# Gated cross-attention, quantised feed-forward, warping-path mixing and gated expert feed-forward

A Trainium2 kernel in raw Bass, and a series of changes to it. Each change is traced through the code, then its result is given.

The kernel runs one hand-synchronised instruction stream per engine, and named semaphores order all work between the streams. After attention and a requantised feed-forward, it writes squared-distance roots to DRAM and reads them back with the batch on 32 partitions for a row-by-row minimum-path recurrence on the Vector engine. The 128 rows go in five chunks through the two halves of `rring`; SP copies each chunk into `r9` on 128 partitions, and the `MIN`, `DIAG`, `LEFT`, `SCAN` and `CUT` stages of one chunk are interleaved with the row steps of the next. SP and Activation copy the resulting steps into `kb`, and a backtrack loop over 128 rows turns them into path ends, from which masks and a mixed residual follow. A normalisation, a threshold search over the gate logits and eight split-precision experts finish the output.

## The inputs

The reference program's inputs, by name, type and shape:

~~~text
x: float32 [32, 128, 128]
ctx_1024: float32 [32, 128, 128]
g_xattn: float32 [2]
g_ffn: float32 [2]
L0_xattn_ifgate_w: float32 [16, 384]
L0_xattn_ifgate_b: float32 [16]
L0_xattn_outnorm_w: float32 [128]
L0_ffn_W1: float32 [512, 128]
L0_ffn_b1: float32 [512]
L0_ffn_W2: float32 [128, 512]
L0_ffn_b2: float32 [128]
L1_ffn_gate_weight: float32 [8, 128]
L1_ffn_w1: float32 [8, 512, 128]
L1_ffn_b1: float32 [8, 512]
L1_ffn_w2: float32 [8, 128, 512]
L1_ffn_b2: float32 [8, 128]
~~~

## The kernel

This version passes the check below. Parts that the changes do not touch are left out, as marked.

~~~python
from contextlib import ExitStack
import concourse.bass as bass
import concourse.mybir as mybir
F32 = mybir.dt.float32
BF16 = mybir.dt.bfloat16
I32 = mybir.dt.int32
U32 = mybir.dt.uint32
ALU = mybir.AluOpType
ACT = mybir.ActivationFunctionType
AX = mybir.AxisListType.X
P = 128
B = 32
D = 128
NH, DH = 8, 16
HID = 512
NC = HID // P
E = 8
G4 = B // 4
TOK = B * P
KTH = 4 * 128 * 6
MAGIC = 12582912.0
BIG = 1e30
LN_EPS, NORM_EPS, BACKEND_EPS = 1e-5, 1e-6, 5e-5
GATE_CAP = 15.0
VW = DH + 1
RC = 32
CHUNKS = [(0, 32), (32, 32), (64, 32), (96, 16), (112, 16)]
NRC = len(CHUNKS)
R9 = 5 * 16
MIN, DIAG, LEFT, SCAN, CUT = range(5)
PLACE_0 = 9
BACK = [sum(5 * rows // 4 for _, rows in CHUNKS[:c]) for c in range(NRC)]
LEFT_DONE = [BACK[c] + 3 * CHUNKS[c][1] // 4 for c in range(NRC - 1)] + [BACK[-1] + 3]
CUT_DONE = [BACK[c] + 5 * CHUNKS[c][1] // 4 for c in range(NRC - 1)] + [BACK[-1] + 6 + CHUNKS[-1][1] // 4]
SHIFT = [31] + [29 - 2 * n for n in range(15)] + [0]
ROUNDS = len(SHIFT)
NS = 2
RW = P + 1
def program(nc, x, ctx_, g_x, g_f, if_w, if_b, on_w, a_w1, a_b1, a_w2, a_b2, gate_w, m_w1, m_b1, m_w2, m_b2, out):
    with ExitStack() as stack:
        def sb(name, shape, dt=F32):
            return stack.enter_context(nc.sbuf_tensor(name, shape, dt))
        def sem(name):
            return stack.enter_context(nc.semaphore(name))
        def dram(name, shape, dt):
            return nc.dram_tensor(name, shape, dt)
# ... lines 47 to 50 left out
        A = sb("A", [P, 16384])
# ... lines 52 to 54 left out
        PS = stack.enter_context(nc.psum_tensor("PS", [P, 8, 512], F32))
# ... lines 56 to 145 left out
        w1q = slab2[:, 0:256].bitcast(BF16)
        w2q = slab2[:, 256:512].bitcast(BF16).rearrange("p (c d) -> p c d", c=NC)
        aa = sb("aa", [P, B])
        ee = sb("ee", [B, P + 4])
        rowm = sb("rowm", [B, P])
        pathm = Bm[:, 4096:8192].rearrange("p (b j) -> p b j", b=B)
        hmm = sb("hmm", [P, 2, B])
        selw = A[:, 16000:16384].bitcast(BF16).rearrange("p (k n) -> p k n", k=3)
        eT = sb("eT", [P, 2, B])
        ec = sb("ec", [P, B])
        aa_tmp = Bm[:, 10752:14848].rearrange("p (b d) -> p b d", b=B)
        wraw = slab[:, 0:1024].rearrange("p (s c) -> p s c", s=2)
        wcp = slab[:, 1024:2048].rearrange("p (s c) -> p s c", s=2)
        lg = A[:, 15360:15616].rearrange("p (b e) -> p b e", b=B)
        gts = A[:, 15616:15872].rearrange("p (b e) -> p b e", b=B)
        gtT = A[0:32, 15872:16128].rearrange("p (s t) -> p s t", s=2)
        sel = sb("sel", [P, 16])
        seli = sb("seli", [P, 16], U32)
        key, ones32, step = (seli[:, k:k + 1] for k in range(3))
# ... lines 165 to 168 left out
        S = {n: sem(n) for n in (
            "pool_step", "dve_step", "act_step",
            "consts_made", "small_in", "b2_in", "small_turned", "small_kept", "tg_in_ready", "tg_ready",
            "csq_done", "bn_done", "ln_sqrt", "ln_done", "q_turned", "c_turned", "q_kept", "k_kept",
            "gates_summed", "gates_biased", "gates_capped", "nlf_ready", "cumsum_done", "a_ready", "a_turned",
            "m_ready", "m_turned", "m_tok_ready", "expnm_ready", "parts_ready", "mblk_ready", "vaug_ready",
            "kslot_ready", "qslot_ready", "ld_ready", "sc_ready", "exp_done", "prod_done", "av_done", "o_kept",
            "gain_ready", "norm_step", "onto_step", "osq_done", "osum_done", "osqrt_done", "x2_ready",
            "mm_ready", "mm_turned", "mm_global", "mm_spread", "scale_ready", "x_scaled", "xq_ready",
            "xq_turned", "xqT_kept", "aw_in", "w_scaled", "wq_ready", "wq_turned", "wq_kept",
            "ffn1_done", "gelu_done", "h_scaled", "h_cut", "hq_ready", "b2_added", "ffn2_done", "ffn2_added",
            "x3T_turned", "x3T_kept", "dsum_done", "dsq_ready", "dist_ready", "d_out", "row_done", "rowm_done",
            "r9_in", "back_done", "k_made", "k_in",
            "track_done", "e_turned", "e_kept", "far_ready", "path_ready", "expanded", "expanded_added",
            "raw_turned", "raw_kept", "w_split",
            "x4_turned", "x4_kept", "x4_split", "logits_done", "count_ready", "count_all", "gates_ready", "late_added", "bias_added", "gb_kept",
            "gt_turned", "gt_kept", "gb_done", "gb_added", "h_ready", "h_gelu", "h_high", "h_low_even", "h_low_odd", "y_ready",
            "y_added", "stored")}
        x_in = [sem(f"x_in{c}") for c in range(4)]
        ctx_in = [sem(f"ctx_in{c}") for c in range(4)]
        d_in = [sem(f"d_in{c}") for c in range(2)]
        k_last = [sem(f"k_last{q}") for q in range(4)]
        raw_in = [sem(f"raw_in{c}") for c in range(2)]
        def bank(n, a=0, b=512):
            return PS[:, n, a:b]
        def bankb(n):
            return PS[:, n, 0:256].bitcast(BF16)
        def g4(ap, g):
            return ap[:, 4 * g:4 * g + 4]
        def four(ap):
            return ap.rearrange("p (k t) -> p k t", k=4)
        def rep(ap, n):
            return ap.unsqueeze(1).to_broadcast([ap.shape[0], n, ap.shape[1]])
        def heads(m):
            return oall[:, bass.ds(m * 4, 4), :].rearrange("p b (h w) -> p (b h) w", h=NH)
        def last(ap, n):
            return ap.unsqueeze(2).to_broadcast([ap.shape[0], ap.shape[1], n])
        def raw_load(pool, n):
            if n < E:
                dst, src = four(wraw[:, n % 2, :]), m_w1[n].rearrange("(c p) d -> p c d", c=NC)
            else:
                dst, src = wraw[:, n % 2, :], m_w2[n - E]
            pool.dma_start(dst, src).then_inc(raw_in[n % 2], 16)
        def steps_out(sp, c, parts=range(3, -1, -1)):
            first, rows = CHUNKS[c]
            h = rows // 4
            sp.wait_ge(S["back_done"], CUT_DONE[c])
            for q in parts:
                arrived = S["k_in"] if c < NRC - 1 else k_last[q]
                sp.dma_start(kb[0:B, first + h * q:first + h * q + h], ch_d[32 * q:32 * q + 32, 0:h]).then_inc(arrived, 16)
        def back(dve, c, stage, q0, q1):
            h = CHUNKS[c][1] // 4
            q = slice(q0, q1)
            end = c == NRC - 1
            def after(stage):
                dve.wait_ge(S["back_done"], BACK[c] + (stage if end else stage * h + q0) + 1)
            if stage == MIN:
                if q0 == 0:
                    dve.wait_ge(S["r9_in"], R9 * (c + 1))
                    if c >= 1:
                        dve.wait_ge(S["k_made"], c)
                ins = dve.tensor_tensor(ch_m[:, q], r9[:, q0:q1, 0:P], r9[:, q0:q1, 1:RW], ALU.min)
            elif stage == DIAG:
                ins = dve.tensor_tensor(ch_g[:, q], r9[:, q0:q1, 0:P], r9[:, q0:q1, 1:RW], ALU.is_le)
            elif stage == LEFT:
                after(MIN)
                ins = dve.tensor_tensor(ch_m[:, q], r9[:, q0 + 1:q1 + 1, 0:P], ch_m[:, q], ALU.is_ge)
            elif stage == SCAN:
                if not end:
                    dve.wait_ge(S["k_made"], c + 1)
                ks = ch_k[:, q].rearrange("p r j -> p (r j)")
                ins = dve.tensor_tensor_scan(ch_s[:, q, 1:RW].rearrange("p r j -> p (r j)"), ks, ks, 0.0, ALU.max, ALU.max)
            else:
                if end:
                    dve.wait_ge(S["back_done"], CUT_DONE[c] - 1)
                else:
                    after(SCAN)
                if c >= 1:
                    dve.wait_ge(S["k_in"], 64 * c)
                ins = dve.tensor_tensor(ch_d[:, q], ch_s[:, q, 1:RW], ch_s[:, q, 0:P], ALU.subtract)
            ins.then_inc(S["back_done"], 1)
        def back_part(dve, c, n):
            h = CHUNKS[c][1] // 4
            each = 1 if CHUNKS[c + 1][1] == RC else 2
            n -= PLACE_0
            first, wait = 3 * h // each, 3 * h // (1 + each)
            for k in range(each):
                if 0 <= n < first:
                    m = each * n + k
                elif first + wait <= n:
                    m = each * (n - wait) + k
                else:
# ... lines 261 to 265 left out
        def _(sp):
# ... lines 267 to 271 left out
            for c in range(4):
                sp.dma_start(xs[:, 8 * c:8 * c + 8], x[8 * c:8 * c + 8].rearrange("b t d -> t b d")).then_inc(x_in[c], 16)
                sp.dma_start(cs[:, 8 * c:8 * c + 8], ctx_[8 * c:8 * c + 8].rearrange("b t d -> t b d")).then_inc(ctx_in[c], 16)
                if c == 0:
                    for dst, src in small:
                        sp.dma_start(dst, src).then_inc(S["small_in"], 16)
            sp.wait_ge(S["consts_made"], 1)
            for k in range(4):
                sp.dma_start(b2blk[8 * k:8 * k + 8, k, :], m_b2).then_inc(S["b2_in"], 16)
            sp.wait_ge(S["q_turned"], G4)
            sp.dma_start(w1n.rearrange("p (c d) -> p c d", c=NC), a_w1.rearrange("(c p) d -> p c d", c=NC)).then_inc(S["aw_in"], 16)
            sp.dma_start(w2n, a_w2).then_inc(S["aw_in"], 16)
            for g in range(G4):
                sp.wait_ge(S["dist_ready"], g + 1)
                sp.dma_start(d_dram[4 * g:4 * g + 4].rearrange("b i j -> i b j"), g4(dist, g)).then_inc(S["d_out"], 16)
            sp.wait_ge(S["d_out"], 16 * G4)
            for c in range(2):
                sp.dma_start(dring[0:B, c], d_dram[:, RC * c:RC * c + RC]).then_inc(d_in[c], 16)
            for c, (first, rows) in enumerate(CHUNKS):
                if c >= 1:
                    sp.wait_ge(S["back_done"], LEFT_DONE[c - 1])
                h = rows // 4
                above = rring[0:B, (c - 1) % 2, CHUNKS[c - 1][1]] if c else rring[0:B, 0, 0]
                for q in range(4):
                    sp.wait_ge(S["row_done"], first + h * (q + 1))
                    if q == 0:
                        sp.dma_start(r9[0:B, 0], above).then_inc(S["r9_in"], 16)
                    lo = 0 if q else 1
                    sp.dma_start(r9[32 * q:32 * q + 32, lo:h + 1], rring[0:B, c % 2, h * q + lo:h * q + h + 1]).then_inc(S["r9_in"], 16)
                if c >= 1:
                    steps_out(sp, c - 1)
                if c < 2:
                    sp.dma_start(dring[0:B, c], d_dram[:, RC * (c + 2):RC * (c + 3)]).then_inc(d_in[c], 16)
            steps_out(sp, NRC - 1, (3, 1))
            for blk in range(2 * NS):
                sp.wait_ge(S["bias_added"], blk + 1)
                sp.dma_start(out[4 * blk:4 * blk + 4].rearrange("b t d -> t b d"), g4(xs, blk)).then_inc(S["stored"], 16)
            with sp.Fori(2 * NS, G4) as blk:
                sp.wait_ge(S["y_added"], blk * E + (E + 2))
                sp.dma_start(out[bass.ds(blk * 4, 4)].rearrange("b t d -> t b d"),
                             xs[:, bass.ds(blk * 4, 4)]).then_inc(S["stored"], 16)
            sp.wait_ge(S["stored"], 16 * G4)
        @block.gpsimd
        def _(pool):
            steps = [0]
            def link(ins):
                steps[0] += 1
                ins.then_inc(S["pool_step"], 1)
                pool.wait_ge(S["pool_step"], steps[0])
# ... lines 321 to 334 left out
            pool.affine_select(out=tri[:], in_=tri[:], compare_op=ALU.is_ge, fill=0.0, base=0, pattern=line, channel_multiplier=-1)
            pool.affine_select(out=neg[:], in_=neg[:], compare_op=ALU.is_ge, fill=-BIG, base=0, pattern=line, channel_multiplier=-1).then_inc(S["consts_made"], 1)
            for c in range(4):
                pool.wait_ge(ctx_in[c], 16)
# ... lines 339 to 343 left out
            def slot_keys(g, k):
                pool.wait_ge(S["sc_ready"], g * 8 + (2 * k + 2))
                pool.tensor_copy(kslot[:, k % 2, :], kT[:, bass.ds(g * 512 + k * P, P)]).then_inc(S["kslot_ready"], 1)
            def squares(m):
                pool.wait_ge(S["o_kept"], m * 8 + 10)
                o3 = heads(m)[:, :, 0:DH]
                pool.tensor_tensor(osq[:, bass.ds(m * 512, 512)].rearrange("p (m w) -> p m w", w=DH), o3, o3, ALU.mult).then_inc(S["osq_done"], 1)
            def chain(ins, m, i):
                ins.then_inc(S["onto_step"], 1)
                pool.wait_ge(S["onto_step"], m * 3 + i)
            def normed(m):
                pool.wait_ge(S["osum_done"], m + 1)
                t = osq[:, bass.ds(m * 512, 512)]
                f = fin[:, 1, bass.ds(m * 32, 32)]
                chain(pool.tensor_tensor(f, f, mhalf[:], ALU.pow), m, 1)
                chain(pool.tensor_tensor(t.rearrange("p (m w) -> p m w", w=DH), heads(m)[:, :, 0:DH], last(f, DH), ALU.mult), m, 2)
            def onto(m):
                t4 = four(osq[:, bass.ds(m * 512, 512)])
                chain(pool.tensor_tensor(t4, t4, rep(onw_b[:], 4), ALU.mult), m, 3)
                row = xs[:, bass.ds(m * 4, 4), :]
                pool.tensor_tensor(row, row, t4, ALU.add).then_inc(S["x2_ready"], 1)
# ... lines 365 to 369 left out
                slot_keys(g, 2)
                if g:
                    normed(g - 1)
                slot_keys(g, 3)
                if g:
                    onto(g - 1)
            pool.wait_ge(S["scale_ready"], 2)
            pool.wait_ge(S["ln_done"], 2 * G4)
            pool.tensor_tensor(xs[:], xs[:], rep(ab2_b[:], B), ALU.add).then_inc(S["b2_added"], 1)
            for nb in range(G4):
                w = slice(512 * nb, 512 * nb + 512)
                pool.wait_ge(S["h_cut"], nb + 1)
                pool.tensor_scalar(hq[:, :, w], hid[:, :, w], 1.0, -MAGIC, ALU.mult, ALU.add).then_inc(S["hq_ready"], 1)
            raw_load(pool, 0)
            raw_load(pool, 1)
            pool.wait_ge(S["dsum_done"], G4)
            for n in range(2 * E):
                wh, wl = (w1h, w1l) if n < E else (w2h, w2l)
                pool.wait_ge(S["raw_kept"], n + 1)
                if n + 2 < 2 * E:
                    raw_load(pool, n + 2)
                src = four(wcp[:, n % 2, :])
                link(pool.tensor_scalar(wh[:, n % E], src, 1.0, 0.0, ALU.mult, ALU.add))
                pool.tensor_tensor(wl[:, n % E], src, wh[:, n % E], ALU.subtract).then_inc(S["w_split"], 1)
            pool.memset(ch_s[:, :, 0:1], 0.0)
            for c in range(NRC - 1):
# ... lines 396 to 399 left out
            for g in range(G4):
                pool.wait_ge(S["x4_kept"], g + 1)
                w = slice(512 * g, 512 * g + 512)
                pool.tensor_tensor(x4l[:, w], x4f[:, g % 2, :], x4h[:, w], ALU.subtract).then_inc(S["x4_split"], 1)
            def low(blk, e, c):
                pool.wait_ge(S["h_high"], blk * (E * NC) + (e * NC + c + 1))
                pool.tensor_tensor(hl[:, e % 2, c, :], hf[:, c, :], hh[:, e % 2, c, :], ALU.subtract)\
                    .then_inc(S["h_low_even" if c % 2 == 0 else "h_low_odd"], 1)
            with pool.Fori(0, NS) as blk:
                for e in range(E):
# ... lines 410 to 416 left out
        def _(act):
            steps = [0]
            def link(ins):
                steps[0] += 1
                ins.then_inc(S["act_step"], 1)
                act.wait_ge(S["act_step"], steps[0])
            def ln(n):
                for h in range(2):
                    act.wait_ge(S["bn_done"], 2 * n + h + 1)
                    act.activation(lnt[:, 5, 16 * h:16 * h + 16], lnt[:, 4, 16 * h:16 * h + 16], ACT.Sqrt, bias=cst[:, 0:1]).then_inc(S["ln_sqrt"], 1)
            act.sem_inc(S["exp_done"], 2)
            act.sem_inc(S["o_kept"], 2)
# ... lines 429 to 441 left out
            link(act.activation(nlf, pre[:, :, NH:2 * NH], ACT.Exp, scale=-GATE_CAP))
            act.activation(nlf, nlf, ACT.Ln, bias=cst[:, 3:4]).then_inc(S["nlf_ready"], 1)
            act.wait_ge(S["m_tok_ready"], 1)
            act.activation(expnm[:], expnm[:], ACT.Exp).then_inc(S["expnm_ready"], 1)
            act.wait_ge(S["scale_ready"], 1)
            act.activation(wtmp[:, 0:HID], w1n, ACT.Identity, scale=qs[:, 2:3], bias=cst[:, 2:3])
            act.activation(wtmp[:, HID:2 * HID], w2n, ACT.Identity, scale=qs[:, 3:4], bias=cst[:, 2:3]).then_inc(S["w_scaled"], 1)
            with act.Fori(0, G4) as g:
                def keep(m):
                    act.wait_ge(S["av_done"], g * 8 + (m + 3))
                    o = 2 * VW * (m % 2)
                    own = PS[:, 6 + m % 2, o:o + 4 * 7 * VW].rearrange("p (j w) -> p j w", j=4)[:, :, 0:VW]
                    act.activation(oall[:, bass.ds(g * 4 + m // 2, 1), 4 * VW * (m % 2):4 * VW * (m % 2) + 4 * VW]
                                   .rearrange("p b (j w) -> p (b j) w", j=4), own, ACT.Copy).then_inc(S["o_kept"], 1)
# ... lines 456 to 469 left out
            for c in range(4):
                act.wait_ge(S["ln_done"], G4 + 2 * c + 2)
                v = xn[:, 8 * c:8 * c + 8]
                act.activation(v, v, ACT.Identity, scale=qs[:, 8:9], bias=cst[:, 2:3]).then_inc(S["x_scaled"], 1)
            for n in range(2):
                act.wait_ge(S["wq_turned"], n + 1)
                dst = w1q if n == 0 else w2q.rearrange("p c d -> p (c d)")
                act.activation(dst, bankb(5 + n), ACT.Copy).then_inc(S["wq_kept"], 1)
            for nb in range(G4):
                act.wait_ge(S["xq_turned"], nb + 1)
                act.activation(xqT[:, 512 * nb:512 * nb + 512], bankb(nb % 2), ACT.Copy).then_inc(S["xqT_kept"], 1)
                for c in range(NC):
                    act.wait_ge(S["ffn1_done"], NC * nb + c + 1)
                    act.activation(hid[:, c, 512 * nb:512 * nb + 512], bank(2 + c), ACT.Gelu, scale=qs[:, 12:13],
                                   bias=small_t[:, 80 + c:81 + c]).then_inc(S["gelu_done"], 1)
            act.wait_ge(S["scale_ready"], 3)
            for nb in range(G4):
                v = hid[:, :, 512 * nb:512 * nb + 512]
                act.activation(v, v, ACT.Identity, scale=qs[:, 16:17], bias=cst[:, 2:3]).then_inc(S["h_scaled"], 1)
            ln(2)
            for g in range(G4 + 1):
# ... lines 491 to 495 left out
                    act.activation(xTsq[:, g % 2, :], bank(g % 2), ACT.Square).then_inc(S["x3T_kept"], 1)
                if g >= 1:
                    act.wait_ge(S["dsq_ready"], g)
                    act.activation(g4(dist, g - 1), g4(dsq, g - 1), ACT.Sqrt).then_inc(S["dist_ready"], 1)
            for n in range(2 * E):
                if n >= 2:
                    act.wait_ge(S["w_split"], n - 1)
                act.wait_ge(S["raw_turned"], n + 1)
                act.activation(wcp[:, n % 2, :], bank(4 + n % 2), ACT.Copy).then_inc(S["raw_kept"], 1)
            steps_out(act, NRC - 1, (2, 0))
            act.wait_ge(S["e_kept"], 1)
            for g in range(G4):
                for b in range(4 * g, 4 * g + 4):
                    ins = act.activation(pathm[:, b, :], iota2[:], ACT.Abs, bias=ec[:, b:b + 1])
                ins.then_inc(S["far_ready"], 1)
            ln(3)
            for g in range(G4):
                act.wait_ge(S["x4_turned"], g + 1)
                if g >= 2:
                    act.wait_ge(S["logits_done"], g - 1)
                    act.wait_ge(S["x4_split"], g - 1)
                act.activation(x4f[:, g % 2, :], bank(6 + g % 2), ACT.Copy)
                act.activation(x4h[:, 512 * g:512 * g + 512], bank(6 + g % 2), ACT.Copy).then_inc(S["x4_kept"], 1)
            def gelu(blk, e):
                for c in range(NC):
                    act.wait_ge(S["h_ready"], blk * (E * NC) + (e * NC + c + 1))
                    act.wait_ge(S["h_low_even" if c % 2 == 0 else "h_low_odd"], blk * (2 * E) + (2 * e + c // 2 + 1))
                    b1 = small_t[:, 48 + e * NC + c:49 + e * NC + c]
                    act.activation(hf[:, c, :], bank(c), ACT.Gelu_apprx_tanh, bias=b1).then_inc(S["h_gelu"], 1)
            def keep_y(blk, e):
                act.wait_ge(S["y_ready"], blk * E + (e + 3))
                act.activation(ykept[:, bass.ds(blk * (512 * E) + e * 512, 512)], bank(4 + e % 2), ACT.Copy).then_inc(S["y_added"], 1)
# ... lines 528 to 547 left out
        def _(dve):
            steps = [0]
            def link(ins):
                steps[0] += 1
                ins.then_inc(S["dve_step"], 1)
                dve.wait_ge(S["dve_step"], steps[0])
            def ts(out, a, s1, s2, op0, op1=ALU.bypass):
                return dve.tensor_scalar(out, a, s1, s2, op0, op1)
            def ln_stats(n, h):
                w = slice(16 * h, 16 * h + 16)
                t = lambda k: lnt[:, k, w]
                dve.tensor_tensor(t(0), bns[:, w, 1], bns[:, w, 4], ALU.add)
                dve.tensor_tensor(t(1), bns[:, w, 1], bns[:, w, 4], ALU.subtract)
                link(dve.tensor_tensor(t(2), bns[:, w, 2], bns[:, w, 5], ALU.add))
                ts(t(3), t(0), 0.5, None, ALU.mult)
                link(dve.tensor_tensor(t(6), t(1), t(1), ALU.mult))
                link(ts(t(6), t(6), 0.25, None, ALU.mult))
                dve.scalar_tensor_tensor(out=t(4), in0=t(2), scalar=1.0 / D, in1=t(6), op0=ALU.mult, op1=ALU.add).then_inc(S["bn_done"], 1)
            def ln_scales(n, h):
                w = slice(16 * h, 16 * h + 16)
                dve.wait_ge(S["ln_sqrt"], 2 * n + h + 1)
                link(dve.reciprocal(lnt[:, 7, w], lnt[:, 5, w]))
            def ln_apply(h, src, dst):
                for b in range(16 * h, 16 * h + 16):
                    ins = ts(dst[:, b, :], src[:, b, :], lnt[:, 3, b:b + 1], lnt[:, 7, b:b + 1], ALU.subtract, ALU.mult)
                    if b % 4 == 3:
                        ins.then_inc(S["ln_done"], 1)
            def ln(n, src, dst, src_ready=None):
                for h in range(2):
                    for b in range(16 * h, 16 * h + 16):
                        if src_ready is not None:
                            src_ready(b)
                        ins = dve.bn_stats(bns[:, b, :], src[:, b, :])
                    link(ins)
                    ln_stats(n, h)
                for h in range(2):
                    ln_scales(n, h)
                    ln_apply(h, src, dst)
            def spread(n):
                dve.wait_ge(S["mm_turned"], n + 1)
                link(dve.tensor_reduce(gq[0:2, 0:1], PS[0:2, 7, 0:P], AX, ALU.max))
                ts(gq[0:2, 2:4], identf[0:2, 0:2], gq[0:2, 0:1], None, ALU.mult).then_inc(S["mm_global"], 1)
                dve.wait_ge(S["mm_spread"], n + 1)
                link(dve.tensor_copy(mm[:, 2:4], bank(7, P, P + 2)))
# ... lines 592 to 629 left out
            def x_here(b):
                if b % 8 == 0:
                    dve.wait_ge(x_in[b // 8], 16)
# ... lines 633 to 643 left out
            link(dve.scalar_tensor_tensor(out=wtmp[:, HID:2 * HID], in0=w2n, scalar=-1.0, in1=w2n, op0=ALU.mult, op1=ALU.max))
            dve.tensor_reduce(mm[:, 0:2], wtmp.rearrange("p (w c) -> p w c", w=2), AX, ALU.max).then_inc(S["mm_ready"], 1)
            dve.wait_ge(S["gates_summed"], 1)
            dve.tensor_tensor(pre, bank(4).rearrange("p (b w) -> p b w", b=B), rep(ifb_b[:], B), ALU.add).then_inc(S["gates_biased"], 1)
# ... lines 648 to 679 left out
            def weights_of(g, k, half):
                u = g * 8 + (2 * k + half)
                dve.wait_ge(S["exp_done"], u + 3)
                dve.wait_ge(S["sc_ready"], u + 5)
                dve.wait_ge(S["av_done"], u + 1)
                dve.tensor_tensor(smat[:, half, :].rearrange("p (j c) -> p j c", j=2),
                                  decay[:, half, :].rearrange("p (j c) -> p j c", j=2),
                                  PS[:, 2 + 2 * half:4 + 2 * half, 0:256], ALU.mult).then_inc(S["prod_done"], 1)
            def slot_queries(g, k):
                dve.wait_ge(S["sc_ready"], g * 8 + (2 * k + 2))
                for r in range(2):
                    ins = ts(qslot[:, k % 2, r], qT[:, bass.ds(g * 512 + k * P, P)], pm[:, r:r + 1], None, ALU.mult)
                ins.then_inc(S["qslot_ready"], 1)
# ... lines 693 to 701 left out
            def mean_squares(m):
                f = lambda k: fin[:, k, bass.ds(m * 32, 32)]
                dve.wait_ge(S["osq_done"], m + 1)
                chain(dve.tensor_reduce(f(1), osq[:, bass.ds(m * 512, 512)].rearrange("p (m w) -> p m w", w=DH), AX, ALU.add), m, 3)
                dve.scalar_tensor_tensor(out=f(1), in0=f(1), scalar=1.0 / DH, in1=f(2), op0=ALU.mult, op1=ALU.add).then_inc(S["osum_done"], 1)
            def x_stats(m):
                dve.wait_ge(S["x2_ready"], m + 1)
                for k in range(4):
                    dve.bn_stats(bns[:].rearrange("p b s -> p (b s)")[:, bass.ds(m * 24 + 6 * k, 6)],
                                 xs[:].rearrange("p b d -> p (b d)")[:, bass.ds(m * 512 + P * k, P)])
            def x_range(m, w):
                op = ALU.max if w == 0 else ALU.min
                return dve.tensor_reduce(hmm[:, w, bass.ds(m * 4, 4)], xs[:, bass.ds(m * 4, 4), :], AX, op)
            def chain(ins, m, i):
                ins.then_inc(S["norm_step"], 1)
                dve.wait_ge(S["norm_step"], m * 3 + i)
# ... lines 718 to 721 left out
            dve.wait_ge(S["gain_ready"], 1)
            def group(g, norm=True, stats=True, more=True):
                weights_of(g, 0, 0)
                slot_queries(g, 1)
# ... lines 726 to 735 left out
                if not norm:
                    dve.wait_ge(S["w_scaled"], 1)
                    link(ts(wtmp, wtmp, MAGIC - 127.0, MAGIC + 127.0, ALU.max, ALU.min))
                    ts(wqb, wtmp, MAGIC, None, ALU.subtract).then_inc(S["wq_ready"], 1)
                weights_of(g, 2, 0)
                slot_queries(g, 3)
# ... lines 742 to 770 left out
            link(dve.tensor_tensor(four(t), four(t), rep(onw_b[:], 4), ALU.mult))
            dve.tensor_tensor(g4(xs, m), g4(xs, m), four(t), ALU.add).then_inc(S["x2_ready"], 1)
            ln_stats(1, 0)
            x_stats(m)
# ... lines 775 to 781 left out
            link(ts(hmm[:, 1, :], hmm[:, 1, :], -1.0, None, ALU.mult))
            dve.tensor_reduce(mm[:, 0:2], hmm[:], AX, ALU.max).then_inc(S["mm_ready"], 1)
            ln_apply(0, xs, xn)
            spread(1)
# ... lines 786 to 792 left out
            for c in range(4):
                v = xn_w1[:, 1024 * c:1024 * c + 1024]
                dve.wait_ge(S["x_scaled"], c + 1)
                link(ts(v, v, qs[:, affine_x + 2:affine_x + 3], qs[:, affine_x + 3:affine_x + 4], ALU.max, ALU.min))
                ts(xq[:, 1024 * c:1024 * c + 1024], v, MAGIC, None, ALU.subtract).then_inc(S["xq_ready"], 1)
            for nb in range(G4):
                dve.wait_ge(S["gelu_done"], NC * (nb + 1))
                v = hid[:, :, 512 * nb:512 * nb + 512]
                dve.tensor_reduce(hmm[:, 0, NC * nb:NC * nb + NC], v, AX, ALU.max)
# ... lines 802 to 804 left out
            link(dve.tensor_reduce(mm[:, 4:5], hmm[:, 1, :], AX, ALU.min))
            ts(mm[:, 1:2], mm[:, 4:5], -1.0, None, ALU.mult).then_inc(S["mm_ready"], 1)
            spread(2)
            affine_h = 24
            affine(affine_h)
            link(dve.tensor_tensor(qs[:, 13:14], qs[:, affine_h + 1:affine_h + 2], qs[:, 1:2], ALU.mult))
            link(dve.tensor_tensor(qs[:, 13:14], qs[:, 13:14], tg[:, 2:3], ALU.mult))
            dve.tensor_copy(qs[:, 16:17], qs[:, affine_h:affine_h + 1]).then_inc(S["scale_ready"], 1)
            def add2(nb):
                dve.wait_ge(S["ffn2_done"], nb + 1)
                dve.scalar_tensor_tensor(out=g4(xs, nb), in0=four(bank(nb % 2)), scalar=qs[:, 13:14], in1=g4(xs, nb),
                                         op0=ALU.mult, op1=ALU.add).then_inc(S["ffn2_added"], 1)
            def x3_stats(g):
                dve.wait_ge(S["ffn2_added"], g + 1)
                for b in range(4 * g, 4 * g + 4):
                    ins = dve.bn_stats(bns[:, b, :], xs[:, b, :])
                return ins
            dve.wait_ge(S["b2_added"], 1)
            for nb in range(G4):
                v = hid[:, :, 512 * nb:512 * nb + 512]
                dve.wait_ge(S["h_scaled"], nb + 1)
                ts(v, v, qs[:, affine_h + 2:affine_h + 3], qs[:, affine_h + 3:affine_h + 4], ALU.max, ALU.min).then_inc(S["h_cut"], 1)
                if nb >= 3:
                    add2(nb - 3)
                if nb >= 4:
                    ins = x3_stats(nb - 4)
            link(ins)
            ln_stats(2, 0)
            for nb in range(G4 - 3, G4):
                add2(nb)
                x3_stats(nb - 1)
                if nb == G4 - 3:
                    ln_scales(2, 0)
            link(x3_stats(G4 - 1))
            ln_stats(2, 1)
            ln_apply(0, xs, xn)
            ln_scales(2, 1)
            ln_apply(1, xs, xn)
            for g in range(G4):
                dve.wait_ge(S["dsum_done"], g + 1)
                for k in range(4):
                    ins = ts(dsq[:, 4 * g + k, :], bank(2 + g % 2, P * k, P * k + P), aa[:, 4 * g + k:4 * g + k + 1], 0.0, ALU.add, ALU.max)
                ins.then_inc(S["dsq_ready"], 1)
            dve.wait_ge(S["d_out"], 16 * G4)
            dve.memset(rring[0:B, 0, 0, 1:RW], BIG)
            link(dve.memset(rring[0:B, :, :, 0:1], BIG))
            link(dve.memset(rring[0:B, 0, 0, 0:1], 0.0))
            dve.memset(ee[:], 2.0 * (P - 1))
            for c, (first, rows) in enumerate(CHUNKS):
                if c >= 2:
                    dve.wait_ge(S["r9_in"], R9 * (c - 1))
                for r in range(rows):
                    i = first + r
                    if i % RC == 0:
                        dve.wait_ge(d_in[i // RC % 2], 16 * (i // (2 * RC) + 1))
                    if c >= 1 and r == rows - 1:
                        dve.wait_ge(S["r9_in"], R9 * c)
                    if r:
                        above = rring[0:B, c % 2, r]
                    else:
                        above = rring[0:B, (c - 1) % 2, CHUNKS[c - 1][1]] if c else rring[0:B, 0, 0]
                    dve.tensor_tensor(rowm[:], above[:, 1:RW], above[:, 0:P], ALU.min).then_inc(S["rowm_done"], 1)
                    if c >= 1:
                        back_part(dve, c - 1, 2 * r)
                    dve.wait_ge(S["rowm_done"], i + 1)
                    dve.tensor_tensor_scan(rring[0:B, c % 2, r + 1, 1:RW], rowm[:], dring[0:B, i // RC % 2, i % RC], BIG, ALU.min, ALU.add)\
                        .then_inc(S["row_done"], 1)
                    if c >= 1:
                        back_part(dve, c - 1, 2 * r + 1)
                    dve.wait_ge(S["row_done"], i + 1)
                if c >= 1:
                    for n in range(2 * rows, 8 * RC):
# ... lines 877 to 881 left out
            dve.wait_ge(S["back_done"], LEFT_DONE[c])
            dve.tensor_tensor(ch_k[:, 0:h], rep(iota2[:], h), ch_g[:, 0:h], ALU.subtract).then_inc(S["back_done"], 1)
            dve.wait_ge(S["back_done"], LEFT_DONE[c] + 1)
            dve.tensor_tensor(ch_k[:, 0:h], ch_k[:, 0:h], ch_m[:, 0:h], ALU.mult).then_inc(S["back_done"], 1)
            dve.wait_ge(S["back_done"], LEFT_DONE[c] + 2)
            for q in range(h):
                back(dve, c, SCAN, q, q + 1)
            back(dve, c, CUT, 0, h)
            for i in reversed(range(P)):
                first, rows = CHUNKS[-1]
                if i >= first and (P - 1 - i) % (rows // 4) == 0:
                    dve.wait_ge(k_last[(i - first) // (rows // 4)], 16)
                elif i == first - 1:
                    dve.wait_ge(S["k_in"], 64 * (NRC - 1))
                dve.scalar_tensor_tensor(out=rowm[:], in0=iota2[0:B], scalar=ee[:, i + 1:i + 2], in1=kb[0:B, i, :],
                                         op0=ALU.is_le, op1=ALU.mult, accum_out=ee[:, i:i + 1]).then_inc(S["track_done"], 1)
                dve.wait_ge(S["track_done"], P - i)
            dve.wait_ge(S["e_turned"], 1)
            ends = bank(0, 0, 2 * B).rearrange("p (w b) -> p w b", w=2)
            link(dve.tensor_copy(eT[:, 0, :], ends[:, 0]))
            dve.tensor_tensor(ec[:], eT[:, 0, :], ends[:, 1], ALU.add)
            link(dve.tensor_tensor(eT[:, 1, :], ends[:, 1], eT[:, 0, :], ALU.subtract))
            link(ts(eT[:, 1, :], eT[:, 1, :], 0.5, None, ALU.mult))
            ts(ec[:], ec[:], -0.5, None, ALU.mult).then_inc(S["e_kept"], 1)
            def path_of(g):
                dve.wait_ge(S["far_ready"], g + 1)
                for b in range(4 * g, 4 * g + 4):
                    ins = ts(path[:, b, :], pathm[:, b, :], eT[:, 1, b:b + 1], None, ALU.is_le)
                ins.then_inc(S["path_ready"], 1)
            def add_expanded(g):
                dve.wait_ge(S["expanded"], g + 1)
                dve.scalar_tensor_tensor(out=g4(xs, g), in0=four(bank(1 + g % 2)), scalar=tg[:, 1:2], in1=g4(xs, g),
                                         op0=ALU.mult, op1=ALU.add).then_inc(S["expanded_added"], 1)
            def stats(g):
                dve.wait_ge(S["expanded_added"], g + 1)
                for b in range(4 * g, 4 * g + 4):
                    ins = dve.bn_stats(bns[:, b, :], xs[:, b, :])
                return ins
            for g in range(G4):
                path_of(g)
                if g >= 1:
                    add_expanded(g - 1)
                if g >= 2:
                    ins = stats(g - 2)
                if g == 5:
                    link(ins)
                    ln_stats(3, 0)
                if g == 6:
                    ln_scales(3, 0)
            ln_apply(0, xs, x4)
            add_expanded(7)
            stats(6)
            link(stats(7))
            ln_stats(3, 1)
            ln_scales(3, 1)
            ln_apply(1, xs, x4)
            dve.wait_ge(S["logits_done"], G4)
            lgf = lg.rearrange("p b e -> p (b e)")
            link(dve.tensor_copy(lgf, bank(3, 0, B * E)))
            dve.memset(key, 0)
# ... lines 942 to 945 left out
            def count(k):
                return dve.tensor_scalar(selw[:, k, :], lgf, cand[:, k:k + 1].bitcast(F32), None, ALU.is_lt, ALU.add, accum_out=sel[:, k:k + 1])
            def round_start(n):
                w = 3 if 0 < n < ROUNDS - 1 else 1
                if n:
                    link(dve.scalar_tensor_tensor(out=cand[:, 0:w], in0=digit[:, 0:w], scalar=SHIFT[n], in1=key.to_broadcast([P, w]),
                                                  op0=ALU.logical_shift_left, op1=ALU.bitwise_xor))
                for k in range(w):
                    ins = count(k)
                ins.then_inc(S["count_ready"], 1)
# ... lines 956 to 965 left out
            def gates():
                link(dve.scalar_tensor_tensor(out=gts, in0=lg, scalar=key.bitcast(F32), in1=lg, op0=ALU.is_ge, op1=ALU.mult))
                ts(gts, gts, tg[:, 3:4], None, ALU.mult).then_inc(S["gates_ready"], 1)
            def parts(blk, e):
                search = isinstance(blk, int) and blk < NS
                for c in range(NC):
# ... lines 972 to 977 left out
                    if not search and c % 2:
                        dve.wait_ge(S["h_high"], blk * (E * NC) + (e * NC + c + 1))
                        dve.tensor_tensor(hl[:, e % 2, c, :], hf[:, c, :], hh[:, e % 2, c, :], ALU.subtract).then_inc(S["h_low_odd"], 1)
                if search:
                    round_end(blk * E + e)
# ... lines 983 to 1001 left out
            def bias_sum(blk):
                rows = slice(512 * blk, 512 * blk + 512) if isinstance(blk, int) else bass.ds(blk * 512, 512)
                row = xs[:].rearrange("p b d -> p (b d)")[:, rows]
                return dve.tensor_tensor(row, row, gbias[:, rows], ALU.add)
# ... lines 1006 to 1042 left out
            def spread(n):
                pe.wait_ge(S["mm_ready"], n + 1)
                pe.transpose(PS[0:2, 7, 0:P], mm[:, 0:2], identf[:]).then_inc(S["mm_turned"], 1)
                pe.wait_ge(S["mm_global"], n + 1)
                pe.matmul(bank(7, P, P + 2), ones[0:2, :], gq[0:2, 2:4], start=True, stop=True).then_inc(S["mm_spread"], 1)
# ... lines 1048 to 1098 left out
                def weigh(k, half):
                    u = g * 8 + (2 * k + half)
                    pe.wait_ge(S["prod_done"], u + 3)
                    pe.wait_ge(S["o_kept"], u + 1)
                    for j in range(4):
                        v6 = vaug[:, bass.ds(g * 4 + k, 1), 2 * VW * half:2 * VW * half + 6 * VW].rearrange("p b w -> p (b w)")
                        ins = pe.matmul(bank(6 + half, 6 * VW * j, 6 * VW * (j + 1)), smat[:, half, P * j:P * j + P], v6, start=True, stop=True)
                    ins.then_inc(S["av_done"], 1)
# ... lines 1107 to 1235 left out
            def counts(n):
                w = 1 if n in (0, ROUNDS - 1) else 3
                pe.wait_ge(S["count_ready"], n + 1)
                pe.matmul(bank(7, 0, w), ones[:], sel[:, 0:w], start=True, stop=True).then_inc(S["count_all"], 1)
            def gated_bias(e):
                if e - 1 < G4:
                    if e >= 2:
                        pe.wait_ge(S["gt_kept"], e - 1)
                    pe.transpose(PS[0:32, 6, 0:P], gts[:, 4 * e - 4:4 * e, :].rearrange("p b e -> p (b e)"), identf[:]).then_inc(S["gt_turned"], 1)
                if e >= 2:
                    if e >= 3:
                        pe.wait_ge(S["gb_kept"], e - 2)
                    pe.matmul(bank(7), gtT[:, (e - 2) % 2, :], b2blk[:].rearrange("p k d -> p (k d)"), start=True, stop=True).then_inc(S["gb_done"], 1)
# ... lines 1249 to 1274 left out
_INS = ['x', 'ctx_1024', 'g_xattn', 'g_ffn', 'L0_xattn_ifgate_w', 'L0_xattn_ifgate_b', 'L0_xattn_outnorm_w', 'L0_ffn_W1',
        'L0_ffn_b1', 'L0_ffn_W2', 'L0_ffn_b2', 'L1_ffn_gate_weight', 'L1_ffn_w1', 'L1_ffn_b1', 'L1_ffn_w2', 'L1_ffn_b2']
_OUTS = [((32, 128, 128), 'float32')]
def kernel(**inputs):
# ... lines 1279 to 1284 left out
    for name in _INS:
        a = _np.ascontiguousarray(inputs[name])
        arrays[f"in_{name}_dram"] = a
        args.append(nc.dram_tensor(f"in_{name}_dram", a.shape, _mybir.dt.from_np(a.dtype), kind="ExternalInput").ap())
    for i, (shape, dtype) in enumerate(_OUTS):
        dt = _mybir.dt.from_np(_np.dtype(dtype))
        args.append(nc.dram_tensor(f"out_{i}_dram", shape, dt, kind="ExternalOutput").ap())
# ... lines 1292 to 1296 left out
~~~

## The check

Each version is built for the chip and then run in the instruction-level simulator with its race detector on. The run must end, and the outputs must be finite and agree with the reference within bounds. A version can fail by a data race (a PSUM bank conflict among them), a semaphore race, a deadlock, NaN or inf, wrong values, a read of memory that it has not written, or a refusal by the build. The simulator fills memory that was never written with NaN and refuses most reads of bytes that still belong to an earlier tile.

## Change 1, to the kernel above

~~~diff
--- before.py
+++ after.py
@@ -292,10 +292,9 @@
                     sp.wait_ge(S["back_done"], LEFT_DONE[c - 1])
                 h = rows // 4
                 above = rring[0:B, (c - 1) % 2, CHUNKS[c - 1][1]] if c else rring[0:B, 0, 0]
+                sp.dma_start(r9[0:B, 0], above).then_inc(S["r9_in"], 16)
                 for q in range(4):
                     sp.wait_ge(S["row_done"], first + h * (q + 1))
-                    if q == 0:
-                        sp.dma_start(r9[0:B, 0], above).then_inc(S["r9_in"], 16)
                     lo = 0 if q else 1
                     sp.dma_start(r9[32 * q:32 * q + 32, lo:h + 1], rring[0:B, c % 2, h * q + lo:h * q + h + 1]).then_inc(S["r9_in"], 16)
                 if c >= 1:
@@ -846,8 +845,9 @@
                     ins = ts(dsq[:, 4 * g + k, :], bank(2 + g % 2, P * k, P * k + P), aa[:, 4 * g + k:4 * g + k + 1], 0.0, ALU.add, ALU.max)
                 ins.then_inc(S["dsq_ready"], 1)
             dve.wait_ge(S["d_out"], 16 * G4)
+            dve.memset(rring[0:B, :, :, 0:1], BIG)
             dve.memset(rring[0:B, 0, 0, 1:RW], BIG)
-            link(dve.memset(rring[0:B, :, :, 0:1], BIG))
+            link(dve.memset(rring[0:B, 1, 0, 0:1], BIG))
             link(dve.memset(rring[0:B, 0, 0, 0:1], 0.0))
             dve.memset(ee[:], 2.0 * (P - 1))
             for c, (first, rows) in enumerate(CHUNKS):
@@ -897,16 +897,14 @@
                                          op0=ALU.is_le, op1=ALU.mult, accum_out=ee[:, i:i + 1]).then_inc(S["track_done"], 1)
                 dve.wait_ge(S["track_done"], P - i)
             dve.wait_ge(S["e_turned"], 1)
-            ends = bank(0, 0, 2 * B).rearrange("p (w b) -> p w b", w=2)
-            link(dve.tensor_copy(eT[:, 0, :], ends[:, 0]))
-            dve.tensor_tensor(ec[:], eT[:, 0, :], ends[:, 1], ALU.add)
-            link(dve.tensor_tensor(eT[:, 1, :], ends[:, 1], eT[:, 0, :], ALU.subtract))
-            link(ts(eT[:, 1, :], eT[:, 1, :], 0.5, None, ALU.mult))
-            ts(ec[:], ec[:], -0.5, None, ALU.mult).then_inc(S["e_kept"], 1)
+            link(dve.tensor_copy(eT[:], bank(0, 0, 2 * B).rearrange("p (w b) -> p w b", w=2)))
             def path_of(g):
-                dve.wait_ge(S["far_ready"], g + 1)
                 for b in range(4 * g, 4 * g + 4):
-                    ins = ts(path[:, b, :], pathm[:, b, :], eT[:, 1, b:b + 1], None, ALU.is_le)
+                    ins = ts(pathm[:, b, :], iota2[:], eT[:, 1, b:b + 1], None, ALU.is_le)
+                link(ins)
+                for b in range(4 * g, 4 * g + 4):
+                    ins = dve.scalar_tensor_tensor(out=path[:, b, :], in0=iota2[:], scalar=eT[:, 0, b:b + 1], in1=pathm[:, b, :],
+                                                   op0=ALU.is_ge, op1=ALU.mult)
                 ins.then_inc(S["path_ready"], 1)
             def add_expanded(g):
                 dve.wait_ge(S["expanded"], g + 1)
@@ -917,18 +915,22 @@
                 for b in range(4 * g, 4 * g + 4):
                     ins = dve.bn_stats(bns[:, b, :], xs[:, b, :])
                 return ins
-            for g in range(G4):
+            path_of(0)
+            for g in range(1, 6):
                 path_of(g)
-                if g >= 1:
-                    add_expanded(g - 1)
+                add_expanded(g - 1)
                 if g >= 2:
                     ins = stats(g - 2)
-                if g == 5:
-                    link(ins)
-                    ln_stats(3, 0)
-                if g == 6:
-                    ln_scales(3, 0)
+            link(ins)
+            ln_stats(3, 0)
+            path_of(6)
+            add_expanded(5)
+            ln_scales(3, 0)
             ln_apply(0, xs, x4)
+            path_of(7)
+            add_expanded(6)
+            stats(4)
+            stats(5)
             add_expanded(7)
             stats(6)
             link(stats(7))
~~~

The change issues the `r9[0:B, 0]` copy before the `row_done` waits, rearranges the `rring` memsets, and computes the path masks on the Vector engine from `iota2` and `eT`. Two things are to be checked: whether every remaining wait on `e_kept` still has an increment to satisfy it, and whether the first chunk's copy of `rring[0:B, 0, 0]` is ordered after the memsets that fill it.

Activation still executes `act.wait_ge(S["e_kept"], 1)`, and the diff deletes the `ts(ec[:], ec[:], -0.5, None, ALU.mult)` that incremented it. Activation would stop short of `ln(3)`, and `ln_scales(3, 0)` would wait for `ln_sqrt` at 7. That fault lies behind all row steps and the backtrack.

SP's first copy of `rring[0:B, 0, 0]` stands behind `d_out` at 128, the same count that releases the memsets, so it is unordered against them. Two `dring` loads are issued ahead of it.

The Vector queue likely needs less time. `dve.memset(rring[0:B, :, :, 0:1], BIG)` writes 66 elements per partition without an increment, the next memset writes 128 others, and `link(dve.memset(rring[0:B, 1, 0, 0:1], BIG))` rewrites half 1, row 0, column 0. `link` waits only after issuing it. Two writes to one element have no wait between them: a race, met first. Both store `BIG`, so a chip would be unharmed by this pair.

Verdict: it fails with a data race.

Result: the version failed with a data race.

~~~text
RaceCondition: Single-core race (core 0)
WRITE(Bm) without proper synchronization with prior op WRITE(Bm) which is DVE instruction #618, but this WRITE is only synchronized with DVE instructions through #617.
Prior Instruction I-2798 : DVE Memset wait:S[d_out]>=128 out=[dt.float32@Bm_set:[[14848, 32], [129, 66]]] mode=Const constant=1900671690 
Current Instruction I-2800 : DVE Memset out=[dt.float32@Bm_set+4257:[[14848, 32], [1, 1]]] mode=Const constant=1900671690  update:S[dve_step]++1
~~~

## Change 2, to the kernel above

~~~diff
--- before.py
+++ after.py
@@ -292,10 +292,9 @@
                     sp.wait_ge(S["back_done"], LEFT_DONE[c - 1])
                 h = rows // 4
                 above = rring[0:B, (c - 1) % 2, CHUNKS[c - 1][1]] if c else rring[0:B, 0, 0]
+                sp.dma_start(r9[0:B, 0], above).then_inc(S["r9_in"], 16)
                 for q in range(4):
                     sp.wait_ge(S["row_done"], first + h * (q + 1))
-                    if q == 0:
-                        sp.dma_start(r9[0:B, 0], above).then_inc(S["r9_in"], 16)
                     lo = 0 if q else 1
                     sp.dma_start(r9[32 * q:32 * q + 32, lo:h + 1], rring[0:B, c % 2, h * q + lo:h * q + h + 1]).then_inc(S["r9_in"], 16)
                 if c >= 1:
~~~

The change issues the copy of `above` into `r9[0:B, 0]` ahead of the loop over quarters, before that chunk's first wait on `row_done`. Two things are to be checked: whether for later chunks `LEFT_DONE[c - 1]` and earlier `row_done` waits cover both the row read and the `r9` slot written, and whether for the first chunk `rring[0:B, 0, 0]` is filled before the copy reads it.

For c >= 1 `above` is `rring[0:B, (c - 1) % 2, CHUNKS[c - 1][1]]`, the last row of the earlier chunk. SP's previous iteration waited at q = 3 for that chunk's full `row_done` count, 32 when c is 1, so the row is complete. The slot `r9[0:B, 0]` is read by `MIN` and `DIAG`. `LEFT_DONE[c - 1]`, 24 when c is 1, counts the 3 x 8 stage increments, and SP waits for it before the copy. Later chunks hold.

For c = 0 SP has no `LEFT_DONE` wait. Its last wait is `sp.wait_ge(S["d_out"], 16 * G4)`, followed by two `dring` loads. The Vector engine waits for the same count and then issues `dve.memset(rring[0:B, 0, 0, 1:RW], BIG)` and the two column memsets. `link` makes the Vector queue wait on `dve_step`, and SP's `row_done` wait, at 8, now stands behind the copy. The copy reads 129 elements of row 0 with nothing ordering it after the memset of 128 of them. It is a read racing a write, and on a chip old bytes could become the row above row 0.

Verdict: it fails with a data race.

Result: the version failed with a data race.

~~~text
RaceCondition: Single-core race (core 0)
READ(Bm) without proper synchronization with prior op WRITE(Bm) which is DVE instruction #618, but this READ is only synchronized with DVE instructions through #617. The current op is SDMA packets on HWDGE queue of SP (qSPDynamicHW) engines 0,1,2,3,4,5,6,7,8,9,10,11,12,13,14,15 (#33 on engine 0).
Prior Instruction I-2798 : DVE Memset wait:S[d_out]>=128 out=[dt.float32@Bm_set+1:[[14848, 32], [1, 128]]] mode=Const constant=1900671690 
Current Instruction I-96 :  SP DMACopy out=[dt.float32@Bm_set+8514:[[14848, 32], [1, 129]]] in=[dt.float32@Bm_set:[[14848, 32], [1, 129]]] queue=qSPDynamicHW mode=Copy oob_is_err=True cce_op=AluOpType.bypass single_packet=False ant_dge_precooked=False  update:S[r9_in]+=16
~~~

## Change 3, to the kernel above

~~~diff
--- before.py
+++ after.py
@@ -28,7 +28,7 @@
 NRC = len(CHUNKS)
 R9 = 5 * 16
 MIN, DIAG, LEFT, SCAN, CUT = range(5)
-PLACE_0 = 9
+PLACE_0 = 7
 BACK = [sum(5 * rows // 4 for _, rows in CHUNKS[:c]) for c in range(NRC)]
 LEFT_DONE = [BACK[c] + 3 * CHUNKS[c][1] // 4 for c in range(NRC - 1)] + [BACK[-1] + 3]
 CUT_DONE = [BACK[c] + 5 * CHUNKS[c][1] // 4 for c in range(NRC - 1)] + [BACK[-1] + 6 + CHUNKS[-1][1] // 4]
~~~

The change lowers `PLACE_0` from 9 to 7, so `back_part` starts the previous chunk's backward stages two slots earlier among the row steps. Two things are to be checked: whether the `r9_in` wait in the earlier `MIN` stage can be met without Vector work queued behind it, and whether the `SCAN` and `CUT` stages still follow their `k_made`, `back_done` and `k_in` counts.

`n -= PLACE_0` turns a slot into a stage index, so the first `MIN` of a chunk moves to slot 7, behind the scan of row r = 3 of the next chunk. It waits for 80 more on `r9_in`: five copies of 16, which SP issues after `row_done` up to the chunk's last row and after `LEFT_DONE` of the chunk before. The Vector engine waited for those rows before starting the next chunk, and those stages belong to the previous chunk's slots. Nothing the wait needs is queued behind it.

With `first` 24 and `wait` 12 the stages take slots 7 to 30 and 43 to 58 of 64; over the first 16-row chunk they take 7 to 18 and 27 to 34, and `range(2 * rows, 8 * RC)` continues from 32. The sequence of m stays the same. `SCAN` waits for `k_made` at c + 1. `CUT` waits for its `SCAN` count in `back_done` and for `k_in` at `64 * c`, four copies of 16 per earlier chunk. These are counts, not slots, so two slots less leave each order in force.

Verdict: it passes the check.

Result: the version passed the check.
